# Two-layer graph network with residual layer normalisation over a dense adjacency

A Trainium2 kernel in Tile, and a series of changes to it. Each change is traced through the code, then its result is given.

The kernel walks the 4096 by 4096 adjacency in 64 steps, eight row groups of 512 by eight column slabs taken from the last to the first, and loads each slab as a BF16 tile of the 23-slot `a16` pool by a Pool-queue DMA six steps ahead. On each step PE counts later neighbours and builds 2^-rank weights in `weigh`, which ScalarE and VectorE turn into bit patterns, and `gather` sums the first layer into PSUM. Hooks registered with `at` run the first epilogue of every group but the last, mostly during the next group's steps, and fill `x1hl`, from which `some_sums` forms early second-layer partial sums, while `keep_next` moves some slabs into FP8 tiles. A tail after the loop finishes the second-layer sums with `own` and runs the last normalisations. `manual_schedule` names all five engines, so each queue keeps the code's order, and Tile places the waits and gives out the slots.

## The reference

~~~python
import numpy as np
import jax
import jax.numpy as jnp
def _softmax(x, axis=-1):
    return jax.nn.softmax(x, axis=axis)
def _gelu(x):
    return jax.nn.gelu(x, approximate=True)
def _silu(x):
    return jax.nn.silu(x)
def _sigmoid(x):
    return jax.nn.sigmoid(x)
def _layernorm(x, axis=-1, eps=1e-5):
    m = jnp.mean(x, axis=axis, keepdims=True)
    v = jnp.var(x, axis=axis, keepdims=True)
    return (x - m) / jnp.sqrt(v + eps)
def _scatter_add(tgt, idx, src, axis=0):
    return tgt.at[idx].add(src)
def _segment_sum(src, seg, n):
    return jax.ops.segment_sum(src, seg, n)
kernel_name = 'mk_adj_resnorm_d2_adj_64_6da680'
def setup_inputs(seed: int = 0):
    np.random.seed(seed)
    _w = jnp.asarray
    def _rec_inputs():
        import jax
        import jax.numpy as jnp
        _gk = jax.random.key(seed)
        x = -9.806e-05 + 1 * jax.random.normal(jax.random.fold_in(_gk, 1), (4096, 64), jnp.float32)
        _a = jax.random.bernoulli(jax.random.fold_in(_gk, 2), 0.00390625, (4096, 4096))
        _af = _a.astype(jnp.float32)
        adj = _af
        return x, adj
    x, adj = _rec_inputs()
    def _L0_gnn_setup():
        import jax, jax.numpy as jnp
        import numpy as np
        N, D_IN, D_OUT = (8192, 64, 64)
        MAX_NEIGH = 100
        DECAY = 0.5
        key = jax.random.key(seed)
        k1, k2, k3, k4 = jax.random.split(key, 4)
        stdv = 1.0 / np.sqrt(D_OUT)
        inputs = {'input': jax.random.normal(k1, (N, D_IN), dtype=jnp.float32), 'adj': jax.random.randint(k2, (N, N), 0, 2).astype(jnp.float32), 'weight': jax.random.uniform(k3, (D_IN, D_OUT), minval=-stdv, maxval=stdv, dtype=jnp.float32), 'bias': jax.random.uniform(k4, (D_OUT,), minval=-stdv, maxval=stdv, dtype=jnp.float32)}
        return inputs
    _L0_gnn_all = _L0_gnn_setup()
    _L0_gnn_in = {k: v for k, v in _L0_gnn_all.items() if k in ('weight', 'bias', )}
    del _L0_gnn_all
    def _L1_gnn_setup():
        import jax, jax.numpy as jnp
        import numpy as np
        N, D_IN, D_OUT = (16384, 64, 64)
        AVG_DEG = 32.0
        L2_EPS = 1e-12
        key = jax.random.key(seed)
        kx, ka, kw, kb = jax.random.split(key, 4)
        X = jax.random.normal(kx, (N, D_IN), dtype=jnp.float32)
        adj = (jax.random.uniform(ka, (N, N)) < AVG_DEG / N).astype(jnp.float32)
        bound = 1.0 / np.sqrt(2 * D_IN)
        W = jax.random.uniform(kw, (2 * D_IN, D_OUT), dtype=jnp.float32, minval=-bound, maxval=bound)
        b = jax.random.uniform(kb, (D_OUT,), dtype=jnp.float32, minval=-bound, maxval=bound)
        return {'X': X, 'adj': adj, 'W': W, 'b': b}
    _L1_gnn_all = _L1_gnn_setup()
    _L1_gnn_in = {k: v for k, v in _L1_gnn_all.items() if k in ('W', 'b', )}
    del _L1_gnn_all
    return {
        "x": x,
        "adj": adj,
        "L0_gnn_weight": _L0_gnn_in["weight"],
        "L0_gnn_bias": _L0_gnn_in["bias"],
        "L1_gnn_W": _L1_gnn_in["W"],
        "L1_gnn_b": _L1_gnn_in["b"],
    }
def reference(x, adj, L0_gnn_weight, L0_gnn_bias, L1_gnn_W, L1_gnn_b):
    import jax
    import jax.numpy as jnp
    def _L0_gnn_ref(input, adj, weight, bias):
        import jax, jax.numpy as jnp
        import numpy as np
        N, D_IN, D_OUT = (8192, 64, 64)
        MAX_NEIGH = 100
        DECAY = 0.5
        support = input @ weight
        mask = (adj != 0).astype(support.dtype)
        rank = jnp.cumsum(mask, axis=1)
        deg = rank[:, -1:]
        k = jnp.minimum(deg, float(MAX_NEIGH))
        pos = rank - (deg - k)
        w = mask * jnp.where(pos > 0, DECAY ** (k - pos), 0.0)
        out = w @ support + bias
        return out
    def _L1_gnn_ref(X, adj, W, b):
        import jax, jax.numpy as jnp
        import numpy as np
        N, D_IN, D_OUT = (16384, 64, 64)
        AVG_DEG = 32.0
        L2_EPS = 1e-12
        deg = jnp.clip(jnp.sum(adj, axis=1, keepdims=True) + 1.0, 1.0, None)
        h_neigh = (adj @ X + X) / deg
        concat = jnp.concatenate([X, h_neigh], axis=1)
        z = concat @ W + b
        out = jax.nn.relu(z)
        norm = jnp.linalg.norm(out, axis=1, keepdims=True)
        return out / jnp.maximum(norm, L2_EPS)
    x = _layernorm(x + _L0_gnn_ref(x, adj, L0_gnn_weight, L0_gnn_bias), axis=-1)
    x = _layernorm(x + _L1_gnn_ref(x, adj, L1_gnn_W, L1_gnn_b), axis=-1)
    return x
~~~

## The kernel

This version passes the check below.

~~~python
from collections import defaultdict
from contextlib import ExitStack
import concourse.bass as bass
import concourse.tile as tile
from concourse import mybir
from concourse.bass import ts
from concourse._compat import with_exitstack
F32 = mybir.dt.float32
BF16 = mybir.dt.bfloat16
FP16 = mybir.dt.float16
F8 = mybir.dt.float8e4
I16 = mybir.dt.int16
I32 = mybir.dt.int32
AF = mybir.ActivationFunctionType
ALU = mybir.AluOpType
AX = mybir.AxisListType
PE = mybir.EngineType.PE
ACT = mybir.EngineType.Activation
DVE = mybir.EngineType.DVE
POOL = mybir.EngineType.Pool
SP = mybir.EngineType.SP
P = 128
R = 512
TB = R // P
KB = 4
H = P // 2
MAX_NEIGH = 100
STEP = 128.0
W_EXP = 127 - MAX_NEIGH
LO = 2048.0
LN_EPS = 1e-5
L2_EPS = 1e-12
QUOTA = 4
KEPT = 4
@with_exitstack
def adj_resnorm_kernel(
    ctx: ExitStack,
    tc: tile.TileContext,
    x: bass.AP,
    x_pairs: bass.AP,
    adjT: bass.AP,
    w0: bass.AP,
    b0: bass.AP,
    w1: bass.AP,
    b1: bass.AP,
    out: bass.AP,
):
    nc = tc.nc
    D = w0.shape[0]
    NG, NK = adjT.shape[0], adjT.shape[1]
    NB = NK * KB
    NH = 2 * NB
    NS = NG * NK
    PSUM = bass.MemoryType.PSUM
    const = ctx.enter_context(tc.tile_pool(name="const", bufs=1))
    a16p = ctx.enter_context(tc.tile_pool(name="a16", bufs=23))
    a8p = ctx.enter_context(tc.tile_pool(name="a8", bufs=KEPT * (NK - KEPT)))
    wp = ctx.enter_context(tc.tile_pool(name="wp", bufs=2))
    epi = ctx.enter_context(tc.tile_pool(name="epi", bufs=2))
    one = ctx.enter_context(tc.tile_pool(name="one", bufs=3))
    small = ctx.enter_context(tc.tile_pool(name="small", bufs=2))
    ps_v = ctx.enter_context(tc.tile_pool(name="ps_v", bufs=2, space=PSUM))
    ps_a = ctx.enter_context(tc.tile_pool(name="ps_a", bufs=1, space=PSUM))
    ps_m = ctx.enter_context(tc.tile_pool(name="ps_m", bufs=2, space=PSUM))
    ctx.enter_context(tc.manual_schedule(engines={PE, ACT, DVE, POOL, SP}))
    chunks = []
    for g in range(NG):
        n = 1 if g == 0 else 2 if g < 4 else 4
        chunks += [[(g, k) for k in range(k0, k0 - n, -1)] for k0 in range(NK - 1, -1, -n)]
    steps = [s for c in chunks for s in c]
    when = {s: i for i, s in enumerate(steps)}
    A = [[None] * NK for _ in range(NG)]
    loads = iter(steps)
    def load_next(n=1, pieces=1):
        for _ in range(n):
            s = next(loads, None)
            if s is None:
                return
            g, k = s
            a = a16p.tile([P, KB, R], BF16, tag="a16", name=f"a16_{g}_{k}")
            for h in range(pieces):
                qs = slice(h * KB // pieces, (h + 1) * KB // pieces)
                nc.gpsimd.dma_start(out=a[:, qs, :], in_=adjT[g, k][:, qs, :])
            A[g][k] = a
    x1 = const.tile([P, NB, D], F32, name="x1")
    xhl = const.tile([P, NB, 2 * D], FP16, name="xhl")
    x1hl = const.tile([P, NB, 2 * D], FP16, name="x1hl")
    c1 = const.tile([P, NB, D], F32, name="c1")
    xp = c1
    def load_xp(k):
        nc.gpsimd.dma_start(out=xp[:, ts(k, KB), :], in_=x_pairs[:, ts(k, KB), :])
    def load_x(g):
        nc.gpsimd.dma_start(out=x1[:, ts(g, TB), :], in_=x[:, ts(g, TB), :])
    load_next(1, pieces=2)
    dist = epi.tile([P, P], I32, tag="hT", name="dist")
    nc.gpsimd.iota(dist, [[1, P]], base=0, channel_multiplier=-1)
    load_next()
    of_p = epi.tile([P, P], I32, tag="y", name="of_p")
    nc.gpsimd.iota(of_p, [[2, KB], [2 * KB, 16], [1, 2]], base=0, channel_multiplier=-1)
    of_m = epi.tile([P, P], I32, tag="z", name="of_m")
    nc.gpsimd.iota(of_m, [[4, 2], [1, 2], [2 * KB, 16], [2, 2]], base=0, channel_multiplier=-1)
    load_xp(NK - 1)
    for k in range(NK - 2, 2, -1):
        load_next()
        load_xp(k)
    idle = epi.tile([P, R], BF16, tag="near", name="idle")
    nc.vector.memset(idle, 0.0)
    PW = 2 * NK - 2
    pick = const.tile([P, PW + 32], BF16, name="pick")
    nc.vector.memset(pick, 0.0)
    nc.vector.memset(pick[0:H, PW : PW + 1], 1.0)
    nc.vector.memset(pick[H:P, PW + 1 : PW + 2], 1.0)
    ones = const.tile([P, 1], BF16, name="ones")
    nc.vector.memset(ones, 1.0)
    zero = const.tile([P, 1], F32, name="zero")
    nc.vector.memset(zero, 0.0)
    eps_ln = const.tile([P, 1], F32, name="eps_ln")
    nc.vector.memset(eps_ln, LN_EPS)
    ident = const.tile([P, P], F32, name="ident")
    nc.vector.tensor_scalar(ident, dist, 0.0, None, ALU.is_equal)
    has = epi.tile([P, P], BF16, tag="sq", name="has")
    nc.vector.tensor_scalar(has, of_p, 0.0, None, ALU.is_equal)
    past = epi.tile([P, P], BF16, tag="hT", name="past")
    nc.vector.tensor_scalar(past, of_m, 0.0, None, ALU.is_lt)
    mine = const.tile([P, 2 * NK, H], BF16, name="mine")
    for q in range(KB):
        rows = slice(q * 32, (q + 1) * 32)
        one_hot = ident[rows, q * 32 : q * 32 + 2 * NK].unsqueeze(2).to_broadcast([32, 2 * NK, H])
        if q % 2:
            nc.scalar.mul(mine[rows], one_hot, STEP)
        else:
            nc.vector.tensor_scalar(mine[rows], one_hot, STEP, None, ALU.mult)
    tri = const.tile([P, H], BF16, name="tri")
    for c in range(2):
        rows = slice(c * H, (c + 1) * H)
        nc.vector.tensor_scalar(tri[rows], dist[rows, rows], 0.0, -STEP, ALU.is_lt, ALU.mult)
        nc.vector.scalar_tensor_tensor(
            tri[rows], ident[rows, rows], STEP * MAX_NEIGH, tri[rows], ALU.mult, ALU.add
        )
    most = const.tile([P, 1], F32, name="most")
    nc.vector.memset(most, MAX_NEIGH)
    less = const.tile([P, 1], F32, name="less")
    nc.vector.memset(less, -STEP * MAX_NEIGH)
    w0_sb = const.tile([P, D], F32, name="w0_sb")
    wn_sb = const.tile([P, D], F32, name="wn_sb")
    w1_sb = const.tile([D + 1, 2 * D], F32, name="w1_sb")
    b0_sb = const.tile([P, D], F32, name="b0_sb")
    part = {}
    deg = const.tile([P, NB], F32, name="deg")
    least = const.tile([P, NB], F32, name="least")
    power = const.tile([P, 2 * TB], F32, name="power")
    nc.vector.memset(power, -0.5)
    x1T = const.tile([D + 1, R], F32, name="x1T")
    nc.vector.memset(x1T[D : D + 1, :], 1.0)
    def load_weights():
        nc.sync.dma_start(out=w0_sb[0:D, :], in_=w0)
        nc.sync.dma_start(out=w0_sb[D:P, :], in_=w0)
        nc.sync.dma_start(out=b0_sb, in_=b0.partition_broadcast(P))
        nc.sync.dma_start(out=w1_sb[0:D, 0:D], in_=w1[0:D, :])
        nc.sync.dma_start(out=w1_sb[0:D, D : 2 * D], in_=w1[D : 2 * D, :])
        nc.sync.dma_start(out=w1_sb[D : D + 1, 0:D], in_=b1[None, :])
        nc.sync.dma_start(out=wn_sb[0:D, :], in_=w1[D : 2 * D, :])
        nc.sync.dma_start(out=wn_sb[D:P, :], in_=w1[D : 2 * D, :])
    xrs = {}
    def split_x(k):
        bs = ts(k, KB)
        nc.scalar.copy(xhl[:, bs, 0:D], xp[:, bs, :])
        xrs[k] = epi.tile([P, KB, D], F32, tag="z", name=f"xr_{k}")
        nc.gpsimd.tensor_tensor(xrs[k], xp[:, bs, :], xhl[:, bs, 0:D], ALU.subtract)
    def split_x_low(k):
        nc.vector.tensor_scalar(xhl[:, ts(k, KB), D : 2 * D], xrs[k], LO, None, ALU.mult)
    def prepare():
        nc.vector.tensor_scalar(w0_sb[0:D, :], w0_sb[0:D, :], 2.0**W_EXP, None, ALU.mult)
        nc.vector.tensor_scalar(w0_sb[D:P, :], w0_sb[D:P, :], 2.0**W_EXP / LO, None, ALU.mult)
        nc.vector.memset(w1_sb[D : D + 1, D : 2 * D], 0.0)
    def prepare_last():
        nc.vector.tensor_scalar(wn_sb[D:P, :], wn_sb[D:P, :], 1.0 / LO, None, ALU.mult)
    def add_b0(g):
        xs = x1[:, ts(g, TB), :]
        nc.gpsimd.tensor_tensor(xs, xs, b0_sb.unsqueeze(1).to_broadcast([P, TB, D]), ALU.add)
    cnt = {}
    cs = {}
    near = {}
    def count(g, k, first, last):
        if first:
            cnt[g] = ps_m.tile([P, R], F32, tag="m", name=f"cnt_{g}_{k}")
        for q in range(KB):
            nc.tensor.matmul(
                cnt[g][q * 32 : (q + 1) * 32, :],
                lhsT=pick[:, PW - 2 * k : PW - 2 * k + 32],
                rhs=A[g][k][:, q, :],
                start=first,
                stop=last,
            )
        if last:
            new = one.tile([P, R], BF16, tag="cs", name=f"cs_{g}_{k}")
            if g in cs:
                nc.vector.tensor_tensor(new, cnt[g], cs[g], ALU.add)
            else:
                nc.vector.tensor_copy(new, cnt[g])
            cs[g] = new
    def spread(g, k):
        pr = ps_m.tile([P, R], F32, tag="m", name=f"rep_{g}_{k}")
        nc.tensor.matmul(pr, lhsT=further, rhs=cs[g], start=True, stop=True)
        near[g] = epi.tile([P, R], BF16, tag="near", name=f"near_{g}_{k}")
        nc.scalar.activation(near[g], pr, AF.Relu, bias=most, scale=-1.0)
    halves = [slice(0, H), slice(H, P)]
    def weigh(g, k, nr):
        w = wp.tile([P, KB, R], I16, tag="w", name=f"w_{g}_{k}")
        v = [ps_v.tile([P, 2, R], F32, tag="v", name=f"v_{g}_{k}_{i}") for i in range(2)]
        for i in range(2):
            for r in range(2):
                for c in range(2):
                    nc.tensor.matmul(
                        v[i][halves[c], r, :],
                        lhsT=tri[halves[r], :],
                        rhs=A[g][k][halves[r], 2 * i + c, :],
                        start=True,
                        stop=False,
                    )
        for i in range(2):
            for r in range(2):
                rows = slice((2 * i + r) * 32, (2 * i + r + 1) * 32)
                nc.tensor.matmul(
                    v[i][:, r, :],
                    lhsT=mine[rows, 2 * k : 2 * k + 2, :],
                    rhs=nr[rows, :],
                    start=False,
                    stop=True,
                )
        nc.scalar.activation(w[:, 0:2, :], v[0], AF.Relu, bias=less)
        nc.vector.tensor_scalar(w[:, 2:4, :], v[1], -STEP * MAX_NEIGH, 0.0, ALU.add, ALU.max)
        return w
    acc0 = {}
    def gather(g, k, w):
        if k == NK - 1:
            acc0[g] = ps_a.tile([P, R], F32, tag="acc0", name=f"acc0_{g}")
        for q in range(KB):
            b = k * KB + q
            nc.tensor.matmul(
                acc0[g],
                lhsT=xhl[:, b, :],
                rhs=w[:, q, :].bitcast(BF16),
                start=(k, q) == (NK - 1, 0),
                stop=(k, q) == (0, KB - 1),
            )
    def second(acc, g, b, first, last):
        nc.tensor.matmul(acc, lhsT=x1hl[:, b, :], rhs=A[g][b // KB][:, b % KB, :], start=first, stop=last)
    to_keep = [(g, k, h) for g in range(KEPT) for k in range(NK - 1, KEPT - 1, -1) for h in range(2)]
    kept = {}
    def keep_next():
        if not to_keep:
            return
        g, k, h = to_keep.pop(0)
        if h == 0:
            kept[g, k] = a8p.tile([P, KB, R], F8, tag="a8", name=f"a8_{g}_{k}")
        qs = slice(h * KB // 2, (h + 1) * KB // 2)
        nc.scalar.copy(kept[g, k][:, qs, :], A[g][k][:, qs, :], saturate=False)
        if h == 1:
            A[g][k] = kept[g, k]
    jobs = [(0, 0, 2), (1, 0, 2), (2, 0, 2), (3, 0, 3), (2, 2, 4), (0, 2, 4), (1, 2, 4)]
    jobs += [(4, 0, 4), (5, 0, 5), (6, 0, 3)]
    have = {g: 0 for g in range(NG)}
    acc1 = {}
    todo = [(g, b, b == k0 * KB, b == k1 * KB - 1) for g, k0, k1 in jobs for b in range(k0 * KB, k1 * KB)]
    def ready(i, g, b):
        k = b // KB
        return i >= NK * (k + 1) + 6 and i >= when[g, k]
    def evict_part(g):
        acc = acc1.pop(g)
        if g in part:
            nc.vector.tensor_tensor(part[g], acc, part[g], ALU.add)
        else:
            part[g] = const.tile([P, R], F32, name=f"part_{g}")
            nc.vector.tensor_copy(part[g], acc)
    def some_sums(i, n):
        done = None
        while n and todo and done is None and ready(i, todo[0][0], todo[0][1]):
            g, b, first, last = todo.pop(0)
            if first:
                acc1[g] = ps_a.tile([P, R], F32, tag="acc1", name=f"acc_part_{g}_{b}")
            second(acc1[g], g, b, first, last)
            have[g] = b // KB + 1
            n -= 1
            if last:
                done = g
        return done
    ep = {}
    def root_a(v, eps, name):
        s = small.tile([P, v.shape[1]], F32, tag="s", name=f"s_{name}")
        nc.scalar.activation(s, v, AF.Sqrt, bias=eps)
        return s
    def root_b(s, v, eps, name):
        q = small.tile([P, v.shape[1]], F32, tag="q", name=f"q_{name}")
        nc.vector.tensor_tensor(q, s, s, ALU.mult)
        nc.vector.scalar_tensor_tensor(q, q, eps, v, ALU.add, ALU.add)
        r = small.tile([P, v.shape[1]], F32, tag="r", name=f"r_{name}")
        nc.vector.reciprocal(q, q)
        nc.vector.scalar_tensor_tensor(r, s, 2.0, q, ALU.mult, ALU.mult)
        return r
    def root_p(v, eps, name, tag):
        n = v.shape[1]
        r = small.tile([P, n], F32, tag=tag, name=f"{tag}_{name}")
        if eps:
            nc.gpsimd.tensor_scalar(r, v, eps, None, ALU.add)
            v = r
        nc.gpsimd.tensor_tensor(r, v, power[:, 0:n], ALU.pow)
        return r
    def moments(y, name):
        n = y.shape[1]
        st = small.tile([P, n, 6], F32, tag="st", name=f"st_{name}")
        mv = small.tile([P, n, 2], F32, tag="mv", name=f"mv_{name}")
        for t in range(n):
            nc.vector.bn_stats(st[:, t, :], y[:, t, :])
        for t in range(n):
            nc.vector.bn_aggr(mv[:, t, :], st[:, t, :])
        return mv
    def first_hT(g):
        ep["hT", g] = epi.tile([P, R], F32, tag="hT", name=f"hT0_{g}")
        nc.scalar.copy(ep["hT", g], acc0[g])
    def first_pz(g):
        pz = ep["pz", g] = ps_m.tile([P, TB, D + 1], F32, tag="m", name=f"pz0_{g}")
        for t in range(TB):
            nc.tensor.matmul(pz[:, t, 0:D], lhsT=ep["hT", g][:, ts(t, P)], rhs=w0_sb, start=True, stop=True)
        for t in range(TB):
            nc.tensor.matmul(pz[:, t, D : D + 1], lhsT=cs[g][:, ts(t, P)], rhs=ones, start=True, stop=True)
    def first_y(g):
        pz = ep["pz", g]
        y = ep["y", g] = epi.tile([P, TB, D], F32, tag="y", name=f"y0_{g}")
        nc.vector.tensor_tensor(y, pz[:, :, 0:D], x1[:, ts(g, TB), :], ALU.add)
        nc.vector.tensor_scalar(deg[:, ts(g, TB)], pz[:, :, D], 1.0, 1.0, ALU.add, ALU.max)
    def first_mv(g):
        ep["mv", g] = moments(ep["y", g], f"l0_{g}")
    def first_least(g):
        m = least[:, ts(g, TB)]
        nc.vector.tensor_scalar(m, deg[:, ts(g, TB)], L2_EPS, None, ALU.mult)
        nc.vector.tensor_tensor(m, m, m, ALU.mult)
    def first_s(g):
        ep["s", g] = root_a(ep["mv", g][:, :, 1], eps_ln, f"l0_{g}")
    def first_r(g):
        ep["r", g] = root_b(ep["s", g], ep["mv", g][:, :, 1], eps_ln, f"l0_{g}")
    def first_x1(g):
        mv, y, r = ep["mv", g], ep["y", g], ep["r", g]
        for t in range(TB):
            nc.vector.tensor_scalar(
                x1[:, g * TB + t, :], y[:, t, :], mv[:, t, 0:1], r[:, t : t + 1], ALU.subtract, ALU.mult
            )
    def first_hi(g):
        nc.scalar.copy(x1hl[:, ts(g, TB), 0:D], x1[:, ts(g, TB), :])
    def first_xl(g):
        xl = ep["xl", g] = epi.tile([P, TB, D], F32, tag="z", name=f"xl_{g}")
        nc.vector.tensor_tensor(xl, x1[:, ts(g, TB), :], x1hl[:, ts(g, TB), 0:D], ALU.subtract)
    def first_lo(g):
        nc.scalar.mul(x1hl[:, ts(g, TB), D : 2 * D], ep["xl", g], LO)
    def first_px(g):
        px = ep["px", g] = ps_m.tile([D, R], F32, tag="m", name=f"px_{g}")
        for t in range(TB):
            nc.tensor.transpose(px[:, ts(t, P)], x1[:, g * TB + t, :], ident)
    def first_x1T(g):
        nc.scalar.copy(x1T[0:D, :], ep["px", g])
    def first_pu(g):
        pu = ep["pu", g] = ps_m.tile([P, TB, 2 * D], F32, tag="m", name=f"pu_{g}")
        for t in range(TB):
            nc.tensor.matmul(pu[:, t, :], lhsT=x1T[:, ts(t, P)], rhs=w1_sb, start=True, stop=True)
    def first_c1(g):
        pu = ep["pu", g]
        t1 = epi.tile([P, TB, D], F32, tag="sq", name=f"t1_{g}")
        nc.vector.tensor_tensor(t1, pu[:, :, 0:D], deg[:, ts(g, TB)].unsqueeze(2).to_broadcast([P, TB, D]), ALU.mult)
        nc.vector.tensor_tensor(c1[:, ts(g, TB), :], pu[:, :, D : 2 * D], t1, ALU.add)
    hooks = defaultdict(list)
    def at(i, engine, fn, *args):
        hooks[i, engine].append((fn, args))
    def run(i, engine):
        for fn, args in hooks.pop((i, engine), []):
            fn(*args)
    for k in range(NK):
        i = when[0, k]
        at(i, POOL, split_x, k)
        at(i, DVE, split_x_low, k)
    at(NK - 2, DVE, prepare)
    at(2 * NK + 2, DVE, prepare_last)
    for g in range(NG):
        at(NK * g + 3, POOL, load_x, g)
        at(NK * g + 7, POOL, add_b0, g)
    for g in range(NG - 1):
        i = NK * (g + 1)
        at(i + 1, ACT, first_hT, g)
        at(i + 1, PE, first_pz, g)
        at(i + 2, DVE, first_y, g)
        at(i + 2, DVE, first_mv, g)
        at(i + 3, "ACT, late", first_s, g)
        at(i + 4, DVE, first_r, g)
        at(i + 4, DVE, first_x1, g)
        at(i + 5, ACT, first_hi, g)
        at(i + 5, DVE, first_xl, g)
        at(i + 5, PE, first_px, g)
        at(i + 6, ACT, first_lo, g)
        at(i + 6, ACT, first_x1T, g)
        at(i + 6, PE, first_pu, g)
        at(i + 6, DVE, first_least, g)
        at(i + 8, DVE, first_c1, g)
    pi = ps_m.tile([P, R], F32, tag="m", name="pi")
    for i in range(12):
        nc.tensor.matmul(pi, lhsT=idle[:, 0:P], rhs=idle, start=True, stop=True)
    pf = ps_m.tile([P, P], F32, tag="m", name="pf")
    nc.tensor.matmul(pf, lhsT=has[0:NH, :], rhs=past[0:NH, :], start=True, stop=True)
    further = const.tile([P, P], BF16, name="further")
    nc.vector.tensor_copy(further, pf)
    count(0, NK - 1, True, True)
    nc.vector.memset(w0_sb, 0.0)
    load_weights()
    spread(0, NK - 1)
    held = None
    for c, chunk in enumerate(chunks):
        ahead = chunks[c + 1] if c + 1 < len(chunks) else []
        n, m = len(chunk), len(ahead)
        shares = [ahead[i * m // n : (i + 1) * m // n] for i in range(n)]
        for i in range(0, n - 1, 2):
            shares[i : i + 2] = [shares[i] + shares[i + 1], []]
        nr = near[chunk[0][0]]
        for (g, k), share in zip(chunk, shares):
            i = when[g, k]
            run(i, ACT)
            run(i, POOL)
            load_next()
            if i < 3:
                load_xp(2 - i)
            w = weigh(g, k, nr) if i == 0 else None
            for s in share:
                count(*s, s == ahead[0], s == ahead[-1])
            w = w or weigh(g, k, nr)
            run(i, "ACT, late")
            done = some_sums(i, QUOTA)
            if share and share[-1] == ahead[-1]:
                spread(*ahead[-1])
            if i >= NK:
                keep_next()
            if held is not None:
                gather(*held)
            held = (g, k, w)
            run(i, PE)
            run(i, DVE)
            if done is not None:
                evict_part(done)
    assert not todo
    L = NG - 1
    acc = {}
    a_half, b_half = slice(0, R // 2), slice(R // 2, R)
    def own(g, b0, b1):
        for b in range(b0, b1):
            second(acc[g], g, b, b == have[g] * KB, b == NB - 1)
    def own_half(rows, b0, b1):
        for b in range(b0, b1):
            nc.tensor.matmul(
                acc[L, rows.start],
                lhsT=x1hl[:, b, :],
                rhs=A[L][b // KB][:, b % KB, rows],
                start=b == 0,
                stop=b == NB - 1,
            )
    def last_hT(g):
        ep["hT", g] = epi.tile([P, R], F32, tag="hT", name=f"hT1_{g}")
        if g in part:
            nc.vector.tensor_tensor(ep["hT", g], acc[g], part[g], ALU.add)
        else:
            nc.scalar.copy(ep["hT", g], acc[g])
    def half_hT(rows):
        if rows.start == 0:
            ep["hT", L] = epi.tile([P, R], F32, tag="hT", name=f"hT1_{L}")
        nc.scalar.copy(ep["hT", L][:, rows], acc[L, rows.start])
    def unit(*slabs):
        return "_".join(map(str, slabs)), [g * TB + t for g in slabs for t in range(TB)]
    def half_unit(h):
        return f"{L}{'ab'[h]}", [L * TB + 2 * h, L * TB + 2 * h + 1]
    def spans(bs):
        for t in range(0, len(bs), TB):
            n = min(TB, len(bs) - t)
            yield slice(t, t + n), slice(bs[t], bs[t] + n)
    def last_pz(u):
        name, bs = u
        pz = ep["pz1", name] = ps_m.tile([P, len(bs), D], F32, tag="m", name=f"pz1_{name}")
        for t, b in enumerate(bs):
            h = ep["hT", b // TB]
            nc.tensor.matmul(pz[:, t, :], lhsT=h[:, ts(b % TB, P)], rhs=wn_sb, start=True, stop=True)
    def last_z(u):
        name, bs = u
        z = ep["z", name] = epi.tile([P, len(bs), D], F32, tag="z", name=f"z_{name}")
        for t, c in spans(bs):
            nc.vector.tensor_tensor(z[:, t, :], ep["pz1", name][:, t, :], c1[:, c, :], ALU.add)
    def last_sq(u, on_act):
        name, bs = u
        z = ep["z", name]
        sq = ep["sq", name] = epi.tile([P, len(bs), D], F32, tag="sq", name=f"sq_{name}")
        if on_act:
            nc.scalar.activation(sq, z, AF.Relu)
            nc.scalar.activation(sq, sq, AF.Square)
        else:
            nc.vector.scalar_tensor_tensor(sq, z, 0.0, z, ALU.max, ALU.mult)
    def last_ss(u):
        name, bs = u
        ss = ep["ss", name] = small.tile([P, len(bs)], F32, tag="ss", name=f"ss_{name}")
        nc.vector.tensor_reduce(ss, ep["sq", name], AX.X, ALU.add)
        for t, c in spans(bs):
            nc.vector.tensor_tensor(ss[:, t], ss[:, t], least[:, c], ALU.max)
    def last_rn(u, on_pool):
        name, bs = u
        ss = ep["ss", name]
        if on_pool:
            ep["rn", name] = root_p(ss, None, name, "rn")
        else:
            ep["rn", name] = root_b(root_a(ss, zero, f"n_{name}"), ss, zero, f"n_{name}")
    def last_y(u, on_pool):
        name, bs = u
        n = len(bs)
        y = ep["y1", name] = epi.tile([P, n, D], F32, tag="y", name=f"y1_{name}")
        rn = ep["rn", name].unsqueeze(2).to_broadcast([P, n, D])
        nc.vector.scalar_tensor_tensor(y, ep["z", name], 0.0, rn, ALU.max, ALU.mult)
        engine = nc.gpsimd if on_pool else nc.vector
        for t, c in spans(bs):
            engine.tensor_tensor(y[:, t, :], y[:, t, :], x1[:, c, :], ALU.add)
    def last_mv(u):
        name, bs = u
        ep["mv1", name] = moments(ep["y1", name], f"l1_{name}")
    def last_r(u, on_pool):
        name, bs = u
        mv = ep["mv1", name]
        if not on_pool:
            s1 = root_a(mv[:, :, 1], eps_ln, f"l1_{name}")
            ep["r1", name] = root_b(s1, mv[:, :, 1], eps_ln, f"l1_{name}")
            return
        r = ep["r1", name] = root_p(mv[:, :, 1], LN_EPS, name, "r1")
        off = ep["off", name] = small.tile([P, len(bs)], F32, tag="off", name=f"off_{name}")
        nc.gpsimd.tensor_tensor(off, mv[:, :, 0], r, ALU.mult)
        nc.gpsimd.tensor_scalar(off, off, -1.0, None, ALU.mult)
    def last_o(u, on_act):
        name, bs = u
        y, mv, r = ep["y1", name], ep["mv1", name], ep["r1", name]
        o = wp.tile([P, len(bs), D], F32, tag="w", name=f"o_{name}")
        for t in range(len(bs)):
            if on_act:
                off = ep["off", name]
                nc.scalar.activation(
                    o[:, t, :], y[:, t, :], AF.Identity, bias=off[:, t : t + 1], scale=r[:, t : t + 1]
                )
            else:
                nc.vector.tensor_scalar(
                    o[:, t, :], y[:, t, :], mv[:, t, 0:1], r[:, t : t + 1], ALU.subtract, ALU.mult
                )
        for t, c in spans(bs):
            g, c0 = divmod(c.start, TB)
            nc.sync.dma_start(out=out[g][:, c0 : c0 + c.stop - c.start, :], in_=o[:, t, :])
    gather(*held)
    run(NS, DVE)
    first_hT(L)
    va = ps_v.tile([P, 2, R], F32, tag="v", name="va")
    vb = ps_v.tile([P, 2, R], F32, tag="v", name="vb")
    def acc_of(g, tag, rows=R, name=None):
        return ps_a.tile([P, rows], F32, tag=tag, name=f"acc_right_{name or g}")
    acc.update({5: va[:, 0, :], 2: vb[:, 0, :], 1: va[:, 1, :], 4: vb[:, 1, :]})
    acc[0] = acc_of(0, "acc1")
    last = L * KB
    own(5, 20, 24)
    first_pz(L)
    first_y(L)
    first_mv(L)
    first_s(L)
    first_r(L)
    first_x1(L)
    first_hi(L)
    first_xl(L)
    first_lo(L)
    first_least(L)
    own(5, 24, last)
    own(2, 16, last)
    first_px(L)
    first_x1T(L)
    own(0, 16, 24)
    own(5, last, NB)
    last_hT(5)
    own(2, last, NB)
    last_hT(2)
    first_pu(L)
    first_c1(L)
    u = unit(5, 2)
    last_pz(u)
    own(0, 24, NB)
    last_z(u)
    last_sq(u, True)
    last_hT(0)
    last_ss(u)
    last_rn(u, True)
    own(1, 16, NB)
    last_hT(1)
    last_y(u, True)
    own(4, 16, 24)
    v = unit(0, 1)
    last_pz(v)
    own(4, 24, NB)
    last_mv(u)
    last_r(u, True)
    last_z(v)
    last_sq(v, True)
    last_hT(4)
    last_ss(v)
    last_rn(v, True)
    last_o(u, True)
    acc[3] = acc_of(3, "acc0")
    own(3, 12, NB)
    last_y(v, True)
    last_hT(3)
    acc[6] = acc_of(6, "acc1")
    own(6, 12, 20)
    u = unit(4, 3)
    last_pz(u)
    last_mv(v)
    last_r(v, True)
    last_z(u)
    last_sq(u, True)
    last_o(v, True)
    own(6, 20, NB)
    last_ss(u)
    last_rn(u, True)
    last_hT(6)
    acc[L, 0] = acc_of(L, "acc0", R // 2, "7a")
    own_half(a_half, 0, NB // 4)
    v = unit(6)
    last_pz(v)
    own_half(a_half, NB // 4, NB)
    last_z(v)
    last_sq(v, False)
    last_y(u, True)
    last_ss(v)
    last_rn(v, True)
    half_hT(a_half)
    acc[L, R // 2] = acc_of(L, "acc1", R // 2, "7b")
    own_half(b_half, 0, NB // 2)
    last_y(v, False)
    last_mv(u)
    last_r(u, True)
    last_o(u, True)
    u, w = half_unit(0), half_unit(1)
    last_pz(u)
    own_half(b_half, NB // 2, NB)
    last_mv(v)
    last_r(v, True)
    last_z(u)
    last_sq(u, False)
    last_ss(u)
    last_rn(u, True)
    half_hT(b_half)
    last_pz(w)
    last_o(v, True)
    last_y(u, False)
    last_z(w)
    last_sq(w, False)
    last_ss(w)
    last_mv(u)
    last_r(u, True)
    last_rn(w, False)
    last_y(w, False)
    last_o(u, True)
    last_mv(w)
    last_r(w, False)
    last_o(w, False)
_INS = ["x", "x_pairs", "adjT", "L0_gnn_weight", "L0_gnn_bias", "L1_gnn_W", "L1_gnn_b"]
def kernel(**inputs):
    import numpy as np
    import concourse.bacc as bacc
    from concourse.bass_utils import run_bass_kernel_spmd
    n, d = inputs["x"].shape
    arrays = dict(inputs)
    a = np.asarray(arrays.pop("adj")).reshape(n // R, R, n // (KB * P), KB, P)
    arrays["adjT"] = a.transpose(0, 2, 4, 3, 1)
    v = np.asarray(inputs["x"])
    arrays["x"] = v.reshape(n // P, P, d).transpose(1, 0, 2)
    v = v.reshape(n // (2 * P), 2, 2, P // 2, d)
    arrays["x_pairs"] = v.transpose(1, 3, 0, 2, 4).reshape(P, n // P, d)
    nc = bacc.Bacc("TRN2", target_bir_lowering=False, num_devices=1)
    sent, args = {}, []
    for name in _INS:
        v = np.ascontiguousarray(arrays[name])
        sent[f"in_{name}_dram"] = v
        args.append(nc.dram_tensor(f"in_{name}_dram", v.shape, mybir.dt.from_np(v.dtype), kind="ExternalInput").ap())
    args.append(nc.dram_tensor("out_0_dram", (n // R, P, TB, d), F32, kind="ExternalOutput").ap())
    with tile.TileContext(nc) as tc:
        adj_resnorm_kernel(tc, *args)
    r = run_bass_kernel_spmd(nc, [sent], core_ids=[0])
    o = r.results[0]["out_0_dram"]
    return np.ascontiguousarray(o.transpose(0, 2, 1, 3)).reshape(n, d)
~~~

## The check

Each version is built for the chip and then run in the instruction-level simulator with its race detector on. The run must end, and the outputs must be finite and agree with the reference within bounds. A version can fail by a data race (a PSUM bank conflict among them), a semaphore race, a deadlock, NaN or inf, wrong values, a read of memory that it has not written, or a refusal by the build. The simulator fills memory that was never written with NaN and refuses most reads of bytes that still belong to an earlier tile. Tile gives a tile its slot at its first write; tiles of one tag take their slots in the order in which the code first writes them, while other ready work may be reordered; a deadlock over slots is found when the kernel is built.

## Change 1, to the kernel above

~~~diff
--- before.py
+++ after.py
@@ -148,8 +148,6 @@
     part = {}
     deg = const.tile([P, NB], F32, name="deg")
     least = const.tile([P, NB], F32, name="least")
-    power = const.tile([P, 2 * TB], F32, name="power")
-    nc.vector.memset(power, -0.5)
     x1T = const.tile([D + 1, R], F32, name="x1T")
     nc.vector.memset(x1T[D : D + 1, :], 1.0)
     def load_weights():
@@ -297,14 +295,6 @@
         r = small.tile([P, v.shape[1]], F32, tag="r", name=f"r_{name}")
         nc.vector.reciprocal(q, q)
         nc.vector.scalar_tensor_tensor(r, s, 2.0, q, ALU.mult, ALU.mult)
-        return r
-    def root_p(v, eps, name, tag):
-        n = v.shape[1]
-        r = small.tile([P, n], F32, tag=tag, name=f"{tag}_{name}")
-        if eps:
-            nc.gpsimd.tensor_scalar(r, v, eps, None, ALU.add)
-            v = r
-        nc.gpsimd.tensor_tensor(r, v, power[:, 0:n], ALU.pow)
         return r
     def moments(y, name):
         n = y.shape[1]
@@ -502,13 +492,10 @@
         nc.vector.tensor_reduce(ss, ep["sq", name], AX.X, ALU.add)
         for t, c in spans(bs):
             nc.vector.tensor_tensor(ss[:, t], ss[:, t], least[:, c], ALU.max)
-    def last_rn(u, on_pool):
-        name, bs = u
-        ss = ep["ss", name]
-        if on_pool:
-            ep["rn", name] = root_p(ss, None, name, "rn")
-        else:
-            ep["rn", name] = root_b(root_a(ss, zero, f"n_{name}"), ss, zero, f"n_{name}")
+        ep["sn", name] = root_a(ss, zero, f"n_{name}")
+    def last_rn(u):
+        name, bs = u
+        ep["rn", name] = root_b(ep["sn", name], ep["ss", name], zero, f"n_{name}")
     def last_y(u, on_pool):
         name, bs = u
         n = len(bs)
@@ -520,18 +507,15 @@
             engine.tensor_tensor(y[:, t, :], y[:, t, :], x1[:, c, :], ALU.add)
     def last_mv(u):
         name, bs = u
-        ep["mv1", name] = moments(ep["y1", name], f"l1_{name}")
-    def last_r(u, on_pool):
+        mv = ep["mv1", name] = moments(ep["y1", name], f"l1_{name}")
+        ep["s1", name] = root_a(mv[:, :, 1], eps_ln, f"l1_{name}")
+    def last_r(u, on_act):
         name, bs = u
         mv = ep["mv1", name]
-        if not on_pool:
-            s1 = root_a(mv[:, :, 1], eps_ln, f"l1_{name}")
-            ep["r1", name] = root_b(s1, mv[:, :, 1], eps_ln, f"l1_{name}")
-            return
-        r = ep["r1", name] = root_p(mv[:, :, 1], LN_EPS, name, "r1")
-        off = ep["off", name] = small.tile([P, len(bs)], F32, tag="off", name=f"off_{name}")
-        nc.gpsimd.tensor_tensor(off, mv[:, :, 0], r, ALU.mult)
-        nc.gpsimd.tensor_scalar(off, off, -1.0, None, ALU.mult)
+        r = ep["r1", name] = root_b(ep["s1", name], mv[:, :, 1], eps_ln, f"l1_{name}")
+        if on_act:
+            off = ep["off", name] = small.tile([P, len(bs)], F32, tag="off", name=f"off_{name}")
+            nc.vector.scalar_tensor_tensor(off, mv[:, :, 0], -1.0, r, ALU.mult, ALU.mult)
     def last_o(u, on_act):
         name, bs = u
         y, mv, r = ep["y1", name], ep["mv1", name], ep["r1", name]
@@ -588,24 +572,24 @@
     last_sq(u, True)
     last_hT(0)
     last_ss(u)
-    last_rn(u, True)
     own(1, 16, NB)
+    last_rn(u)
     last_hT(1)
     last_y(u, True)
     own(4, 16, 24)
     v = unit(0, 1)
     last_pz(v)
     own(4, 24, NB)
-    last_mv(u)
-    last_r(u, True)
     last_z(v)
     last_sq(v, True)
+    last_mv(u)
+    last_ss(v)
     last_hT(4)
-    last_ss(v)
-    last_rn(v, True)
+    last_r(u, True)
     last_o(u, True)
     acc[3] = acc_of(3, "acc0")
     own(3, 12, NB)
+    last_rn(v)
     last_y(v, True)
     last_hT(3)
     acc[6] = acc_of(6, "acc1")
@@ -613,51 +597,51 @@
     u = unit(4, 3)
     last_pz(u)
     last_mv(v)
-    last_r(v, True)
     last_z(u)
     last_sq(u, True)
+    last_r(v, True)
+    last_ss(u)
     last_o(v, True)
     own(6, 20, NB)
-    last_ss(u)
-    last_rn(u, True)
+    last_rn(u)
+    last_y(u, True)
     last_hT(6)
     acc[L, 0] = acc_of(L, "acc0", R // 2, "7a")
-    own_half(a_half, 0, NB // 4)
+    own_half(a_half, 0, NB // 2)
+    last_mv(u)
     v = unit(6)
     last_pz(v)
-    own_half(a_half, NB // 4, NB)
+    own_half(a_half, NB // 2, NB)
+    last_r(u, True)
     last_z(v)
     last_sq(v, False)
-    last_y(u, True)
     last_ss(v)
-    last_rn(v, True)
     half_hT(a_half)
+    last_o(u, True)
+    last_rn(v)
+    last_y(v, True)
     acc[L, R // 2] = acc_of(L, "acc1", R // 2, "7b")
     own_half(b_half, 0, NB // 2)
-    last_y(v, False)
-    last_mv(u)
-    last_r(u, True)
-    last_o(u, True)
     u, w = half_unit(0), half_unit(1)
     last_pz(u)
     own_half(b_half, NB // 2, NB)
-    last_mv(v)
-    last_r(v, True)
     last_z(u)
     last_sq(u, False)
     last_ss(u)
-    last_rn(u, True)
+    last_mv(v)
+    last_rn(u)
+    last_y(u, False)
     half_hT(b_half)
     last_pz(w)
+    last_r(v, True)
     last_o(v, True)
-    last_y(u, False)
     last_z(w)
     last_sq(w, False)
     last_ss(w)
     last_mv(u)
+    last_rn(w)
+    last_y(w, False)
     last_r(u, True)
-    last_rn(w, False)
-    last_y(w, False)
     last_o(u, True)
     last_mv(w)
     last_r(w, False)
~~~

The change drops `root_p` and its `power` tile, takes every tail square root through `root_a` and `root_b`, issues `root_a` inside `last_ss` and `last_mv`, and reorders the tail calls. Two things are to be checked: whether each `small` tile of tags "s", "q" and "r" gets a slot without waiting on a later instruction, and whether each `last_rn` and `last_r` reads its own unit's root.

`small` has `bufs=2` for each tag. After the tile of `first_s(L)`, the tail first writes the "s" tiles in this order: norm of 5_2, variance of 5_2, norm of 0_1, variance of 0_1, norm and variance of 4_3, norm of 6, norm of 7a, variance of 6, norm of 7b, variances of 7a and 7b. For each of them, the tile two places earlier has had its `root_b` already: `last_rn(u)` for 5_2 precedes `last_ss(v)`, and `last_r(v, True)` for 6 precedes the `last_mv(u)` of 7a. A "q" tile lives inside one `root_b`. An "r" tile ends at `last_y` for a norm and at `last_o` for a variance; `last_o(u, True)` of 4_3, for instance, stands before the `last_rn(u)` of 7a. No slot waits on a later line.

The roots sit under `ep["sn", name]` and `ep["s1", name]`, keyed by unit. While the variance of 5_2 and the norm of 0_1 are both live, `last_r(u, True)` looks up 5_2 and `last_rn(v)` looks up 0_1. `last_ss` takes the maximum with `least` before `root_a`, so the reciprocal sees a positive value.

Verdict: it passes the check.

Result: the version passed the check.

## Change 2, on top of change 1

~~~diff
--- before.py
+++ after.py
@@ -263,7 +263,7 @@
     todo = [(g, b, b == k0 * KB, b == k1 * KB - 1) for g, k0, k1 in jobs for b in range(k0 * KB, k1 * KB)]
     def ready(i, g, b):
         k = b // KB
-        return i >= NK * (k + 1) + 6 and i >= when[g, k]
+        return i >= NK * (k + 1) + 7 and i >= when[g, k]
     def evict_part(g):
         acc = acc1.pop(g)
         if g in part:
@@ -377,17 +377,17 @@
         at(i + 1, ACT, first_hT, g)
         at(i + 1, PE, first_pz, g)
         at(i + 2, DVE, first_y, g)
-        at(i + 2, DVE, first_mv, g)
-        at(i + 3, "ACT, late", first_s, g)
+        at(i + 3, DVE, first_mv, g)
+        at(i + 4, ACT, first_s, g)
         at(i + 4, DVE, first_r, g)
-        at(i + 4, DVE, first_x1, g)
-        at(i + 5, ACT, first_hi, g)
-        at(i + 5, DVE, first_xl, g)
-        at(i + 5, PE, first_px, g)
-        at(i + 6, ACT, first_lo, g)
-        at(i + 6, ACT, first_x1T, g)
-        at(i + 6, PE, first_pu, g)
-        at(i + 6, DVE, first_least, g)
+        at(i + 5, DVE, first_x1, g)
+        at(i + 5, DVE, first_least, g)
+        at(i + 6, ACT, first_hi, g)
+        at(i + 6, DVE, first_xl, g)
+        at(i + 6, PE, first_px, g)
+        at(i + 7, ACT, first_lo, g)
+        at(i + 7, ACT, first_x1T, g)
+        at(i + 7, PE, first_pu, g)
         at(i + 8, DVE, first_c1, g)
     pi = ps_m.tile([P, R], F32, tag="m", name="pi")
     for i in range(12):
@@ -419,7 +419,6 @@
             for s in share:
                 count(*s, s == ahead[0], s == ahead[-1])
             w = w or weigh(g, k, nr)
-            run(i, "ACT, late")
             done = some_sums(i, QUOTA)
             if share and share[-1] == ahead[-1]:
                 spread(*ahead[-1])
@@ -593,7 +592,7 @@
     last_y(v, True)
     last_hT(3)
     acc[6] = acc_of(6, "acc1")
-    own(6, 12, 20)
+    own(6, 0, 8)
     u = unit(4, 3)
     last_pz(u)
     last_mv(v)
@@ -602,7 +601,7 @@
     last_r(v, True)
     last_ss(u)
     last_o(v, True)
-    own(6, 20, NB)
+    own(6, 8, NB)
     last_rn(u)
     last_y(u, True)
     last_hT(6)
~~~

The change moves most first-layer hooks one step later, raises the `ready` offset to 7, and makes the tail's `own(6, ...)` calls run from block 0. Two things are to be checked: whether `acc[6]` with `part[6]` sums each block once from a matmul that starts the group, and whether the `a16` pool has slots for every tile still to be read in the tail.

`jobs` still holds `(6, 0, 3)`, so `part[6]` covers blocks 0 to 11 and `have[6]` is 3. `own` sets the start flag where `b == have[g] * KB`, at b = 12. The matmuls for b = 0 to 11 accumulate unstarted into the "acc1" bank that `acc[0]` used. On a chip the start at b = 12 would discard that sum; only the simulator's rule is broken, and only during a run.

Slots are settled earlier, at the build. Six loads precede the loop and each step issues one, so the last, for (7, 0), is issued at step 57. Tail matmuls still read the `a16` tiles of (3, 3), (4, 4) to (4, 7), (5, 5) to (5, 7), all eight of group 6, and (7, 1) to (7, 7): 1 + 4 + 3 + 8 + 7 = 23, the whole pool.

PE keeps code order, and step 58 holds `count` of (7, 0), ahead of every tail matmul. The count waits for the load, the load for a slot, and every slot for a matmul behind the count. The circle is closed.

Verdict: it deadlocks.

Result: the version deadlocked.

~~~text
DeadlockException: Deadlock detected!
Tile a16_7_0_2501 (needed by I-2502, InstDMACopy from kernel.py::83) is waiting for a slot of tag 'a16' of pool 'a16' (bufs=23); all of that tag's slots are held by a16_3_3_1059, a16_4_4_1371, a16_4_5_1325, a16_4_6_1283, a16_4_7_1234, a16_5_5_1661, a16_5_6_1625, a16_5_7_1577, a16_6_0_2185, a16_6_1_2143, a16_6_2_2109, a16_6_3_2058, a16_6_4_2024, a16_6_5_1981, a16_6_6_1941, a16_6_7_1895, a16_7_1_2460, a16_7_2_2427, a16_7_3_2380, a16_7_4_2350, a16_7_5_2306, a16_7_6_2267, a16_7_7_2222.
If the tiles on a line above must be live at the same time, raise bufs= for their tag or give some of them another tag.
  line 668, in kernel: with tile.TileContext(nc) as tc:
~~~

## Change 3, on top of change 1

~~~diff
--- before.py
+++ after.py
@@ -263,7 +263,7 @@
     todo = [(g, b, b == k0 * KB, b == k1 * KB - 1) for g, k0, k1 in jobs for b in range(k0 * KB, k1 * KB)]
     def ready(i, g, b):
         k = b // KB
-        return i >= NK * (k + 1) + 6 and i >= when[g, k]
+        return i >= NK * (k + 1) + 7 and i >= when[g, k]
     def evict_part(g):
         acc = acc1.pop(g)
         if g in part:
@@ -377,17 +377,17 @@
         at(i + 1, ACT, first_hT, g)
         at(i + 1, PE, first_pz, g)
         at(i + 2, DVE, first_y, g)
-        at(i + 2, DVE, first_mv, g)
-        at(i + 3, "ACT, late", first_s, g)
+        at(i + 3, DVE, first_mv, g)
+        at(i + 4, ACT, first_s, g)
         at(i + 4, DVE, first_r, g)
-        at(i + 4, DVE, first_x1, g)
-        at(i + 5, ACT, first_hi, g)
-        at(i + 5, DVE, first_xl, g)
-        at(i + 5, PE, first_px, g)
-        at(i + 6, ACT, first_lo, g)
-        at(i + 6, ACT, first_x1T, g)
-        at(i + 6, PE, first_pu, g)
-        at(i + 6, DVE, first_least, g)
+        at(i + 5, DVE, first_x1, g)
+        at(i + 5, DVE, first_least, g)
+        at(i + 6, ACT, first_hi, g)
+        at(i + 6, DVE, first_xl, g)
+        at(i + 6, PE, first_px, g)
+        at(i + 7, ACT, first_lo, g)
+        at(i + 7, ACT, first_x1T, g)
+        at(i + 7, PE, first_pu, g)
         at(i + 8, DVE, first_c1, g)
     pi = ps_m.tile([P, R], F32, tag="m", name="pi")
     for i in range(12):
@@ -419,7 +419,6 @@
             for s in share:
                 count(*s, s == ahead[0], s == ahead[-1])
             w = w or weigh(g, k, nr)
-            run(i, "ACT, late")
             done = some_sums(i, QUOTA)
             if share and share[-1] == ahead[-1]:
                 spread(*ahead[-1])
~~~

The change moves most first-layer hooks one step later, runs `first_s` at the ordinary ACT point, and raises the offset in `ready` from 6 to 7. Two things are to be checked: whether both halves of `x1hl` are written before `some_sums` reads them, and whether the later partial sums still free `a16` slots before the loads that need them.

`first_hi` of group k runs at step 8(k + 1) + 6 and `first_lo` at 8(k + 1) + 7, both on ScalarE. `ready` admits a block of group k from step 8(k + 1) + 7. Inside a step `run(i, ACT)` stands before `some_sums`, so both halves of `x1hl` are written in the code ahead of the matmul that reads them, and Tile makes PE wait. `first_s` at i + 4 follows `first_mv` at i + 3 and precedes `first_r` in its own step.

The load issued at step i is tile number i + 6, counted from 0, so it needs i - 16 of the earlier tiles freed from the 23 slots. With offset 7, the sums of groups 0 to 5 end at step 52. By then 16 tiles have FP8 copies and 4 + 4 + 4 + 3 + 4 + 5 = 24 have had their partial sums, 40 in all. Group 6 sums slabs 0, 1 and 2 at steps 55, 56 and 57. The last three loads, at those steps, need 39, 40 and 41 tiles freed, and 40, 41 and 42 are freed earlier in the code. Every earlier load has at least one slot to spare as well.

Verdict: it passes the check.

Result: the version passed the check.

## Change 4, on top of change 1

This one passes the check and is taken as given; a later change starts from it.

~~~diff
--- before.py
+++ after.py
@@ -143,20 +143,24 @@
     nc.vector.memset(less, -STEP * MAX_NEIGH)
     w0_sb = const.tile([P, D], F32, name="w0_sb")
     wn_sb = const.tile([P, D], F32, name="wn_sb")
-    w1_sb = const.tile([D + 1, 2 * D], F32, name="w1_sb")
+    w1_sb = const.tile([P, 2 * D], F32, name="w1_sb")
+    w1_parts = const.tile([P, 3, 2 * D], BF16, name="w1_parts")
+    b1_sb = const.tile([P, D], F32, name="b1_sb")
     b0_sb = const.tile([P, D], F32, name="b0_sb")
     part = {}
     deg = const.tile([P, NB], F32, name="deg")
     least = const.tile([P, NB], F32, name="least")
-    x1T = const.tile([D + 1, R], F32, name="x1T")
-    nc.vector.memset(x1T[D : D + 1, :], 1.0)
+    x1T = const.tile([P, R], FP16, name="x1T")
+    ident16 = const.tile([P, P], FP16, name="ident16")
+    nc.vector.tensor_copy(ident16, ident)
     def load_weights():
         nc.sync.dma_start(out=w0_sb[0:D, :], in_=w0)
         nc.sync.dma_start(out=w0_sb[D:P, :], in_=w0)
         nc.sync.dma_start(out=b0_sb, in_=b0.partition_broadcast(P))
-        nc.sync.dma_start(out=w1_sb[0:D, 0:D], in_=w1[0:D, :])
-        nc.sync.dma_start(out=w1_sb[0:D, D : 2 * D], in_=w1[D : 2 * D, :])
-        nc.sync.dma_start(out=w1_sb[D : D + 1, 0:D], in_=b1[None, :])
+        for h in range(2):
+            for c in range(2):
+                nc.sync.dma_start(out=w1_sb[h * D : (h + 1) * D, c * D : (c + 1) * D], in_=w1[c * D : (c + 1) * D, :])
+        nc.sync.dma_start(out=b1_sb, in_=b1.partition_broadcast(P))
         nc.sync.dma_start(out=wn_sb[0:D, :], in_=w1[D : 2 * D, :])
         nc.sync.dma_start(out=wn_sb[D:P, :], in_=w1[D : 2 * D, :])
     xrs = {}
@@ -170,9 +174,13 @@
     def prepare():
         nc.vector.tensor_scalar(w0_sb[0:D, :], w0_sb[0:D, :], 2.0**W_EXP, None, ALU.mult)
         nc.vector.tensor_scalar(w0_sb[D:P, :], w0_sb[D:P, :], 2.0**W_EXP / LO, None, ALU.mult)
-        nc.vector.memset(w1_sb[D : D + 1, D : 2 * D], 0.0)
     def prepare_last():
         nc.vector.tensor_scalar(wn_sb[D:P, :], wn_sb[D:P, :], 1.0 / LO, None, ALU.mult)
+        nc.vector.tensor_scalar(w1_sb[D:P, :], w1_sb[D:P, :], 1.0 / LO, None, ALU.mult)
+        for j in range(3):
+            nc.vector.tensor_copy(w1_parts[:, j, :], w1_sb)
+            if j < 2:
+                nc.vector.tensor_tensor(w1_sb, w1_sb, w1_parts[:, j, :], ALU.subtract)
     def add_b0(g):
         xs = x1[:, ts(g, TB), :]
         nc.gpsimd.tensor_tensor(xs, xs, b0_sb.unsqueeze(1).to_broadcast([P, TB, D]), ALU.add)
@@ -263,7 +271,7 @@
     todo = [(g, b, b == k0 * KB, b == k1 * KB - 1) for g, k0, k1 in jobs for b in range(k0 * KB, k1 * KB)]
     def ready(i, g, b):
         k = b // KB
-        return i >= NK * (k + 1) + 6 and i >= when[g, k]
+        return i >= NK * (k + 1) + 7 and i >= when[g, k]
     def evict_part(g):
         acc = acc1.pop(g)
         if g in part:
@@ -343,20 +351,31 @@
     def first_lo(g):
         nc.scalar.mul(x1hl[:, ts(g, TB), D : 2 * D], ep["xl", g], LO)
     def first_px(g):
-        px = ep["px", g] = ps_m.tile([D, R], F32, tag="m", name=f"px_{g}")
+        px = ep["px", g] = ps_m.tile([P, R], FP16, tag="m", name=f"px_{g}")
         for t in range(TB):
-            nc.tensor.transpose(px[:, ts(t, P)], x1[:, g * TB + t, :], ident)
+            nc.tensor.transpose(px[:, ts(t, P)], x1hl[:, g * TB + t, :], ident16)
     def first_x1T(g):
-        nc.scalar.copy(x1T[0:D, :], ep["px", g])
+        nc.scalar.copy(x1T, ep["px", g])
     def first_pu(g):
         pu = ep["pu", g] = ps_m.tile([P, TB, 2 * D], F32, tag="m", name=f"pu_{g}")
         for t in range(TB):
-            nc.tensor.matmul(pu[:, t, :], lhsT=x1T[:, ts(t, P)], rhs=w1_sb, start=True, stop=True)
+            for j in range(3):
+                nc.tensor.matmul(
+                    pu[:, t, :], lhsT=x1T[:, ts(t, P)], rhs=w1_parts[:, j, :], start=j == 0, stop=j == 2
+                )
+    def first_b1(g):
+        nc.gpsimd.tensor_tensor(
+            c1[:, ts(g, TB), :],
+            deg[:, ts(g, TB)].unsqueeze(2).to_broadcast([P, TB, D]),
+            b1_sb.unsqueeze(1).to_broadcast([P, TB, D]),
+            ALU.mult,
+        )
     def first_c1(g):
-        pu = ep["pu", g]
+        pu, c = ep["pu", g], c1[:, ts(g, TB), :]
         t1 = epi.tile([P, TB, D], F32, tag="sq", name=f"t1_{g}")
         nc.vector.tensor_tensor(t1, pu[:, :, 0:D], deg[:, ts(g, TB)].unsqueeze(2).to_broadcast([P, TB, D]), ALU.mult)
-        nc.vector.tensor_tensor(c1[:, ts(g, TB), :], pu[:, :, D : 2 * D], t1, ALU.add)
+        nc.vector.tensor_tensor(t1, pu[:, :, D : 2 * D], t1, ALU.add)
+        nc.gpsimd.tensor_tensor(c, c, t1, ALU.add)
     hooks = defaultdict(list)
     def at(i, engine, fn, *args):
         hooks[i, engine].append((fn, args))
@@ -368,7 +387,7 @@
         at(i, POOL, split_x, k)
         at(i, DVE, split_x_low, k)
     at(NK - 2, DVE, prepare)
-    at(2 * NK + 2, DVE, prepare_last)
+    at(NK - 1, DVE, prepare_last)
     for g in range(NG):
         at(NK * g + 3, POOL, load_x, g)
         at(NK * g + 7, POOL, add_b0, g)
@@ -383,11 +402,12 @@
         at(i + 4, DVE, first_x1, g)
         at(i + 5, ACT, first_hi, g)
         at(i + 5, DVE, first_xl, g)
-        at(i + 5, PE, first_px, g)
         at(i + 6, ACT, first_lo, g)
-        at(i + 6, ACT, first_x1T, g)
-        at(i + 6, PE, first_pu, g)
+        at(i + 6, PE, first_px, g)
         at(i + 6, DVE, first_least, g)
+        at(i + 7, POOL, first_b1, g)
+        at(i + 7, ACT, first_x1T, g)
+        at(i + 7, PE, first_pu, g)
         at(i + 8, DVE, first_c1, g)
     pi = ps_m.tile([P, R], F32, tag="m", name="pi")
     for i in range(12):
@@ -556,9 +576,11 @@
     first_least(L)
     own(5, 24, last)
     own(2, 16, last)
+    own(0, 16, 20)
     first_px(L)
+    first_b1(L)
     first_x1T(L)
-    own(0, 16, 24)
+    own(0, 20, 24)
     own(5, last, NB)
     last_hT(5)
     own(2, last, NB)
~~~

## Change 5, on top of change 3

~~~diff
--- before.py
+++ after.py
@@ -257,7 +257,7 @@
         if h == 1:
             A[g][k] = kept[g, k]
     jobs = [(0, 0, 2), (1, 0, 2), (2, 0, 2), (3, 0, 3), (2, 2, 4), (0, 2, 4), (1, 2, 4)]
-    jobs += [(4, 0, 4), (5, 0, 5), (6, 0, 3)]
+    jobs += [(g, 0, g) for g in range(4, NG - 2)]
     have = {g: 0 for g in range(NG)}
     acc1 = {}
     todo = [(g, b, b == k0 * KB, b == k1 * KB - 1) for g, k0, k1 in jobs for b in range(k0 * KB, k1 * KB)]
@@ -601,7 +601,7 @@
     last_r(v, True)
     last_ss(u)
     last_o(v, True)
-    own(6, 20, NB)
+    own(6, 8, NB)
     last_rn(u)
     last_y(u, True)
     last_hT(6)
~~~

The change removes group 6 from the early `jobs` and changes the second tail call for that group from `own(6, 20, NB)` to `own(6, 8, NB)`. Two things are to be checked: whether the first matmul into `acc[6]` carries the start flag given `have[6]`, and whether the two `own(6, ...)` ranges add every block of group 6 exactly once.

`jobs` now names groups 0 to 5 only, and `have` is raised nowhere but in `some_sums`, so `have[6]` stays 0. `own` passes `b == have[g] * KB` as the start flag, which is true for b = 0 alone. The two calls run b from 12 to 19 and from 8 to 31. No matmul into `acc[6]` starts the group.

`acc[6]` takes tag "acc1" of `ps_a`, whose `bufs=1` gives it the bank that `acc[0]` filled. The first matmul of `own(6, 12, 20)`, b = 12, is an accumulation: it reads bytes that still belong to group 0's tile, and the simulator refuses that read. The Trainium skill's PSUM page says that a matmul without the first flag adds where earlier matmuls left the written bit set, so a chip would add group 0's sum to group 6.

The ranges are wrong too: blocks 0 to 7 are never added, 12 to 19 are added twice, and 8 to 11 and 20 to 31 once. That would show only when the outputs are compared, after the refused read.

Verdict: it reads memory that it has not written, or goes out of bounds.

Result: the version read memory that it had not written, or went out of bounds.

~~~text
RuntimeError: Attempt to read data for psum tensor acc_right_6_2985 (id: 234) accessed memory that's potentially conflicting with
  - acc_right_0_2720 (line 541, id: 227)
~~~

## Change 6, on top of change 3

~~~diff
--- before.py
+++ after.py
@@ -257,7 +257,7 @@
         if h == 1:
             A[g][k] = kept[g, k]
     jobs = [(0, 0, 2), (1, 0, 2), (2, 0, 2), (3, 0, 3), (2, 2, 4), (0, 2, 4), (1, 2, 4)]
-    jobs += [(4, 0, 4), (5, 0, 5), (6, 0, 3)]
+    jobs += [(g, 0, g) for g in range(4, NG - 2)]
     have = {g: 0 for g in range(NG)}
     acc1 = {}
     todo = [(g, b, b == k0 * KB, b == k1 * KB - 1) for g, k0, k1 in jobs for b in range(k0 * KB, k1 * KB)]
@@ -592,7 +592,7 @@
     last_y(v, True)
     last_hT(3)
     acc[6] = acc_of(6, "acc1")
-    own(6, 12, 20)
+    own(6, 0, 8)
     u = unit(4, 3)
     last_pz(u)
     last_mv(v)
@@ -601,7 +601,7 @@
     last_r(v, True)
     last_ss(u)
     last_o(v, True)
-    own(6, 20, NB)
+    own(6, 8, NB)
     last_rn(u)
     last_y(u, True)
     last_hT(6)
~~~

The change removes group 6 from the early `jobs` and has the tail sum that group through `own(6, 0, 8)` and `own(6, 8, NB)`. Two things are to be checked: whether `acc[6]` starts at its first block and takes each block once, and whether the `a16` pool's 23 slots hold every tile that must survive until the tail.

Group 6 has left `jobs`, so `have[6]` is 0 and `part` has no entry for it. `own(6, 0, 8)` starts the group at b = 0, `own(6, 8, NB)` goes on to b = 31, where the stop flag falls, and `last_hT(6)` copies `acc[6]` alone. Each of the 32 blocks is added once into a started bank; this place holds.

Those calls read all eight `a16` tiles of group 6 after the loop. Groups 0 to 2 need none there, because slabs 4 to 7 have FP8 copies and 0 to 3 are summed early. Group 3 needs slab 3, group 4 slabs 4 to 7, group 5 slabs 5 to 7, and group 7 all eight: 1 + 4 + 3 + 8 + 8 = 24 tiles for 23 slots.

The Pool queue issues the 64th load, (7, 0), at step 57, when the other 23 hold every slot. Step 58 puts `count` of (7, 0) on PE. It waits for the load; the load waits for a slot; the 23 tiles are freed only by `own` and `own_half` matmuls behind that count on PE. Nothing can move.

Verdict: it deadlocks.

Result: the version deadlocked.

~~~text
DeadlockException: Deadlock detected!
Tile a16_7_0_2492 (needed by I-2493, InstDMACopy from kernel.py::83) is waiting for a slot of tag 'a16' of pool 'a16' (bufs=23); all of that tag's slots are held by a16_3_3_1059, a16_4_4_1371, a16_4_5_1325, a16_4_6_1283, a16_4_7_1234, a16_5_5_1661, a16_5_6_1625, a16_5_7_1577, a16_6_0_2185, a16_6_1_2143, a16_6_2_2109, a16_6_3_2058, a16_6_4_2024, a16_6_5_1981, a16_6_6_1941, a16_6_7_1895, a16_7_1_2455, a16_7_2_2427, a16_7_3_2380, a16_7_4_2350, a16_7_5_2306, a16_7_6_2267, a16_7_7_2222.
If the tiles on a line above must be live at the same time, raise bufs= for their tag or give some of them another tag.
  line 668, in kernel: with tile.TileContext(nc) as tc:
~~~

## Change 7, on top of change 4

~~~diff
--- before.py
+++ after.py
@@ -387,7 +387,7 @@
         at(i, POOL, split_x, k)
         at(i, DVE, split_x_low, k)
     at(NK - 2, DVE, prepare)
-    at(NK - 1, DVE, prepare_last)
+    at(2 * NK + 2, DVE, prepare_last)
     for g in range(NG):
         at(NK * g + 3, POOL, load_x, g)
         at(NK * g + 7, POOL, add_b0, g)
~~~

The change moves the `prepare_last` hook from step `NK - 1` to step `2 * NK + 2`. Two things are to be checked: whether `wn_sb` is scaled before `last_pz` first reads it, and whether `w1_parts` is written before every `first_pu` that reads it.

`prepare_last` is the one place that scales `wn_sb[D:P, :]`. The reader of `wn_sb` is `last_pz`, called only in the tail after all 64 steps. Step `2 * NK + 2` is 18, inside the loop, so the scaling precedes every such read in the code and Tile orders the two. This place holds.

`prepare_last` is also the only writer of `w1_parts`; the setup allocates that tile with no `memset` and no DMA. `first_pu` of group g is registered at `i + 7` with `i = NK * (g + 1)`: step 15 for group 0, step 23 for group 1. At step 15 `run(i, PE)` emits 4 × 3 = 12 matmuls with `rhs=w1_parts[:, j, :]`. The `tensor_copy` calls that fill the three parts are emitted three steps later. Tile takes dependencies from code order, so the matmuls get no wait on a write that comes after them; that write waits for them instead.

The first matmul of `first_pu(0)` therefore reads a `w1_parts` that nothing has written. A chip would carry stale SBUF bytes into group 0's `c1`.

Verdict: it reads memory that it has not written, or goes out of bounds.

Result: the version read memory that it had not written, or went out of bounds.

~~~text
RuntimeError: Attempt to read data for sbuf tensor w1_parts_150 (id: 34) accessed memory that's uninitialized
~~~

## Change 8, on top of change 3

~~~diff
--- before.py
+++ after.py
@@ -263,7 +263,7 @@
     todo = [(g, b, b == k0 * KB, b == k1 * KB - 1) for g, k0, k1 in jobs for b in range(k0 * KB, k1 * KB)]
     def ready(i, g, b):
         k = b // KB
-        return i >= NK * (k + 1) + 7 and i >= when[g, k]
+        return i >= NK * (k + 1) + 6 and i >= when[g, k]
     def evict_part(g):
         acc = acc1.pop(g)
         if g in part:
@@ -592,7 +592,7 @@
     last_y(v, True)
     last_hT(3)
     acc[6] = acc_of(6, "acc1")
-    own(6, 12, 20)
+    own(6, 0, 8)
     u = unit(4, 3)
     last_pz(u)
     last_mv(v)
@@ -601,7 +601,7 @@
     last_r(v, True)
     last_ss(u)
     last_o(v, True)
-    own(6, 20, NB)
+    own(6, 8, NB)
     last_rn(u)
     last_y(u, True)
     last_hT(6)
~~~

The change lowers the offset in `ready` from 7 to 6 and makes the tail's `own(6, ...)` calls run from block 0, leaving `jobs` and the hooks alone. Two things are to be checked: whether `first_lo` has written the low half of `x1hl` before `some_sums` reads it, and whether `a16` has slots for every tile the tail still reads.

`first_lo` of group 0 runs at step 8 + 7 = 15, while `ready` now admits group 0's blocks at step 14. The head of `todo` is b = 0 with `when[0, 0]` = 7, so `some_sums` at step 14 reads `x1hl` blocks 0 to 3 after `first_hi` but before any write of the low halves. That is an unwritten read, and a chip would sum stale bytes. `own(6, 0, 8)` is faulty too: `have[6]` is 3, so its matmuls have no start flag. Both need a run, and the slots are settled at the build.

In the tail, `own` reads the `a16` tiles of (3, 3), (4, 4) to (4, 7), (5, 5) to (5, 7) and now all eight of group 6, and `own_half` those of group 7: 1 + 4 + 3 + 8 + 8 = 24 against 23 slots.

Pool issues the last load, (7, 0), at step 57 with the other 23 resident. PE at step 58 has `count` of (7, 0), which needs that load. The load needs a slot, and each slot needs a tail matmul behind that count.

Verdict: it deadlocks.

Result: the version deadlocked.

~~~text
DeadlockException: Deadlock detected!
Tile a16_7_0_2501 (needed by I-2502, InstDMACopy from kernel.py::83) is waiting for a slot of tag 'a16' of pool 'a16' (bufs=23); all of that tag's slots are held by a16_3_3_1059, a16_4_4_1371, a16_4_5_1325, a16_4_6_1289, a16_4_7_1239, a16_5_5_1661, a16_5_6_1625, a16_5_7_1577, a16_6_0_2189, a16_6_1_2148, a16_6_2_2115, a16_6_3_2062, a16_6_4_2028, a16_6_5_1986, a16_6_6_1946, a16_6_7_1900, a16_7_1_2460, a16_7_2_2427, a16_7_3_2380, a16_7_4_2350, a16_7_5_2312, a16_7_6_2271, a16_7_7_2226.
If the tiles on a line above must be live at the same time, raise bufs= for their tag or give some of them another tag.
  line 668, in kernel: with tile.TileContext(nc) as tc:
~~~
